# A change to a kernel

A Trainium2 kernel in raw Bass. Each change is traced through the code before it is run; then its result is given, and at the end why.

## The inputs

From the reference program:

~~~python
kernel_name = 'mk_flamingo_gated_d2_seqx_r8_c0b0f7'
~~~

The reference program's inputs, by name, type and shape:

~~~text
x: float32 [64, 64, 256]
ctx_512: float32 [64, 64, 64]
g_xattn: float32 [2]
g_ffn: float32 [2]
L0_ffn_gate_w: float32 [64, 256]
L0_ffn_gu_w: float32 [64, 128, 256]
L0_ffn_dp_w: float32 [64, 256, 64]
L0_ffn_sh_gate_w: float32 [64, 256]
L0_ffn_sh_up_w: float32 [64, 256]
L0_ffn_sh_down_w: float32 [256, 64]
L0_ffn_sh_gate1_w: float32 [1, 256]
L1_xattn_Wc: float32 [256, 256]
L1_xattn_bc: float32 [256]
L1_ffn_w_fc: float32 [1024, 256]
L1_ffn_w_proj: float32 [256, 1024]
~~~

## The kernel

This version passes the check below. Parts that the changes do not touch are left out, as marked.

~~~python
import numpy as np
import concourse.bass as bass
from concourse import mybir
ALU = mybir.AluOpType
ACT = mybir.ActivationFunctionType
AX = mybir.AxisListType
F32 = mybir.dt.float32
F16 = mybir.dt.float16
BF16 = mybir.dt.bfloat16
RMAX = bass.bass_isa.ReduceOp.max
P = 128
B, S, H = 64, 64, 256
C = 64
NT = B * S // P
G = 4
E, I = 64, 64
NPAIR = E // 2
CH = 512
NCH = B * S // CH
TPC = CH // P
KT = H // P
FF = 1024
NF = FF // P
PW = KT * 2 * P + H
SMW = 4 * 64
EPS = 1e-5
FP8_MAX = 448.0
GRID = float(2 ** 20)
FLOOR = 1.5 * 2.0 ** 14
LAST = (NT, NT + 2)
LAYERS = ((8, 8), (4, 16))
def const_columns():
    at, out = 0, {}
    for name, width in (("ident", P), ("mask0", 8), ("mask1", 4), ("neg0", 8), ("neg1", 4),
                        ("vmask0", 4 * C), ("vmask1", 2 * C), ("ones0", 4 * 8), ("ones1", 2 * 4)):
        out[name] = (at, width)
        at += width
    return out, at
# ... lines 39 to 42 left out
    def put(name, block):
        a, w = cols[name]
        t[:, a:a + w] = block.reshape(P, w)
    put("ident", np.eye(P))
    for layer, (nk, d) in enumerate(LAYERS):
# ... lines 48 to 55 left out
def selectors():
    r = np.arange(P)[:, None] % E
    return (r == np.arange(NPAIR * P)[None, :] // I).astype(np.float16)
def known(t):
    return isinstance(t, int)
def stand_alone(eng, side):
    eng.sem_inc(side, 1)
def inside(t):
    return not known(t) or 0 <= t < NT
def past(t, n):
    return not known(t) or t >= n
def sweep(eng, step, last):
    for t in range(-3, 4):
        step(t, t % 2)
    with eng.Fori(4, NT - 5, 2) as t:
        step(t, 0)
        step(t + 1, 1)
    for t in range(NT - 4, last + 1):
        step(t, t % 2)
def chunks(eng, body):
    body(0, False, True)
    with eng.Fori(1, NCH - 1) as c:
        body(c, True, True)
    body(NCH - 1, True, False)
def tiles(eng, n, body, tail=0):
    body(0, 0)
    body(1, 1)
    with eng.Fori(2, n - tail - 1, 2) as t:
        body(t, 0)
        body(t + 1, 1)
    for t in range(n - tail, n):
        body(t, t % 2)
def flamingo_block(nc, x_in, ctx, ctxT, gates, consts, sel_in, wpairs, wsmall, wshdown, wc_in, bc_in, wfc_in, wproj_in, out):
    sb = lambda name, shape, dt=F32: nc.alloc_sbuf_tensor(name, shape, dt)
# ... lines 90 to 94 left out
    WH = region[:, 0:NPAIR * PW].rearrange("p (n w) -> p n w", w=PW)
    WL = region[:, NPAIR * PW:2 * NPAIR * PW].rearrange("p (n w) -> p n w", w=PW)
    V = sb("V", [P, B, C])
    KH = sb("KH", [P, B, S], F16)
    KL = sb("KL", [P, B, S], F16)
    gate = sb("gate", [P, 4])
    tg = sb("tg", [P, 4])
# ... lines 102 to 107 left out
    AM, HM, FS = sb("AM", [P, NT]), sb("HM", [P, NCH * NF]), sb("FS", [P, 24])
# ... lines 109 to 132 left out
    XG = [carve([G, C + W0]) for _ in range(2)]
# ... lines 134 to 137 left out
    VD = [carve([2, 4 * W0]) for _ in range(2)]
    EX = [carve([512]) for _ in range(4)]
    PVS = carve([G, P])
    RC = carve([G, 8])
    ON = [carve([H]) for _ in range(2)]
# ... lines 143 to 145 left out
    ONT = [carve([KT, P]) for _ in range(2)]
    XD = [carve([H]) for _ in range(2)]
    used[0] = 0
    XN = carve([H])
    XNH, XNL = carve([KT, CH], F16), carve([KT, CH], F16)
    XCH, XCL = carve([KT, CH], F16), carve([KT, CH], F16)
    WNT, WCT = carve([CH], F16), carve([CH], F16)
    LG, MR, EXL, MK, WU = carve([E]), carve([E]), carve([E]), carve([E]), carve([E])
    WD = carve([2, E])
    V8, NV, SU, RI = carve([8]), carve([1]), carve([1]), carve([1])
    SL = [carve([CH]) for _ in range(2)]
    IN = [carve([CH]) for _ in range(2)]
    IH = [carve([CH], F16) for _ in range(3)]
    IL = [carve([CH], F16) for _ in range(3)]
    SG = carve([CH])
    DT = carve([KT, CH])
    sel = carve([NPAIR, P], F16)
    used[0] = 0
    R, HS, CC, UU = ([carve([CH]) for _ in range(4)] for _ in range(4))
    YO = [carve([H]) for _ in range(TPC)]
    CX = [arena[:, n * 2 * CH:(n + 1) * 2 * CH] for n in range(2)]
    UX = [arena[:, n * 2 * CH:(n + 1) * 2 * CH] for n in range(2, 4)]
    fr = region[:, :].bitcast(F32)
    XF = fr[:, 0:KT * NT * P].rearrange("p (k n) -> p k n", k=KT)
    WF = fr[:, 8192:8192 + KT * FF]
    WP = fr[:, 10240:10240 + NF * H]
    wc = fr[:, 22528:23040].rearrange("p (k h) -> p k h", k=KT)
    bc, bcg = fr[:, 23040:23296], fr[:, 23296:23552]
# ... lines 174 to 179 left out
    bank = [nc.alloc_psum_tensor(f"bank{n}", [P, 512], F32) for n in range(8)]
    def cv(name):
        a, w = cols[name]
        return cst[:, a:a + w]
# ... lines 184 to 186 left out
    FIRST = ((0, 8), (8, B))
# ... lines 188 to 192 left out
    side_v, side_s = sem("side_vector"), sem("side_sync")
    lnames = ("stats", "mv", "ve", "rs", "twice", "out")
    LNA = {n: sem("ln_" + n) for n in lnames}
    LND = {n: sem("lnd_" + n) for n in lnames}
# ... lines 197 to 199 left out
    A = [{n: sem(f"{n}{layer}") for n in names} for layer in range(2)]
    KF = region[:, NPAIR * PW * 2 - 2 * B * S:].bitcast(F32)
    smf = region[:, NPAIR * PW * 2 - 2 * B * S - 2 * (KT * SMW + H):NPAIR * PW * 2 - 2 * B * S].bitcast(F32)
    STAT_BASE = [0, NT, 2 * NT, 0]
    LNS = [LNA, LNA, LNA, LND]
    xv = x_in.rearrange("(n p) h -> p n h", p=P)
    ov = out.rearrange("(n p) h -> p n h", p=P)
    def tile_x(t):
        return x[:, bass.ds(t, 1), :].rearrange("p a h -> p (a h)") if not known(t) else x[:, t, :]
    def attention_shape(layer):
        nk, d = LAYERS[layer]
        return nk, d, nk // 2, C + nk, G * nk * S // 512, nk // 4
    mnames = ("tp_ready", "xt_hi", "xt_ready", "lg_ready", "lg_done", "v8_done", "mr_done", "nv_done", "ex_done", "mk_done",
              "wu_done", "ri_done", "wd_done", "wt_ready", "wt_hi", "wts_ready", "turned",
              "g_ready", "u_ready", "wb_ready", "sl_ready", "ut_done", "in_ready", "ih_ready", "il_ready", "dn_done",
              "z_ready", "sg_ready", "dt_ready", "ft_ready", "ft_done")
    M = {n: sem("m_" + n) for n in mnames}
    ST = NPAIR + 1
    fnames = ("tp_ready", "xf_ready", "am_done", "amx", "ams", "abs_ready", "c_done", "u_done", "x8_ready",
              "wam", "wamx", "was", "wabs", "wc_done", "wu_done", "w8_ready", "hm_done", "hmx",
              "hr", "fs", "h_ready", "r_ready", "hs_ready", "hc_done", "hu_done", "h8_ready", "y_ready", "y_done")
    F = {n: sem("f_" + n) for n in fnames}
    with nc.Block() as block:
        @block.sync
        def _(sp):
            sp.dma_start(cst[:, :], consts).then_inc(d_small, 16)
            sp.dma_start(x[:, 0:4, :], xv[:, 0:4, :]).then_inc(d_x[0], 16)
            for n, g in enumerate(gates):
                sp.dma_start(gate[:, 2 * n:2 * n + 2], g.rearrange("(a d) -> a d", a=1).to_broadcast([P, 2])).then_inc(d_small, 16)
            for part, (b0, b1) in enumerate(FIRST):
                for half in range(2):
# ... lines 231 to 239 left out
            with sp.Fori(2, NPAIR - 1, 2) as n:
                for j in range(2):
                    sp.wait_ge(wlo_done, n + j - 1)
                    stand_alone(sp, side_s)
                    sp.dma_start(stage[j], wpairs[:, bass.ds(n + j, 1), :].rearrange("p a w -> p (a w)")).then_inc(d_w, 16)
                    sp.wait_ge(d_w, 16 * (n + j + 1))
                    stand_alone(sp, side_s)
            sp.wait_ge(A[0]["x_done"], NT)
            sp.wait_ge(wlo_done, NPAIR)
            sp.dma_start(sel.rearrange("p n m -> p (n m)"), sel_in).then_inc(d_sel, 16)
            sp.wait_ge(M["dn_done"], NCH * ST)
            sp.dma_start(wc, wc_in).then_inc(d_late, 16)
            sp.dma_start(bc, bc_in.rearrange("(a d) -> a d", a=1).to_broadcast([P, H])).then_inc(d_late, 16)
            sp.dma_start(WF, wfc_in).then_inc(d_wf, 16)
            sp.dma_start(WP, wproj_in).then_inc(d_wp, 16)
            with sp.Fori(0, NCH) as c:
                for i in range(TPC):
                    sp.wait_ge(F["y_done"], c * TPC + i + 1)
                    stand_alone(sp, side_s)
                    sp.dma_start(ov[:, bass.ds(c * TPC + i, 1), :].rearrange("p a h -> p (a h)"), YO[i]).then_inc(stored[i], 16)
            for i in range(TPC):
                sp.wait_ge(stored[i], 16 * NCH)
        @block.gpsimd
        def _(pool):
# ... lines 264 to 268 left out
            def rstd(t, j, layer):
                n, l = STAT_BASE[layer] + t + 1, LNS[layer]
                pool.wait_ge(l["mv"], n)
                pool.tensor_tensor(ve[:, j, :], mv[:, j, 1:2], epsilon[:, :], ALU.add).then_inc(l["ve"], 1)
                pool.wait_ge(l["ve"], n)
                pool.tensor_tensor(rs[:, j, :], ve[:, j, :], neghalf[:, :], ALU.pow).then_inc(l["rs"], 1)
            def attention(layer, a):
                nk, d, npair, w, _, _ = attention_shape(layer)
                mask, neg = cv(f"mask{layer}"), cv(f"neg{layer}")
                vmask, ones = cv(f"vmask{layer}"), cv(f"ones{layer}")
# ... lines 279 to 282 left out
                for j in range(2):
                    for b in range(2):
                        pool.tensor_copy(VD[j][:, b, 0:npair * w].rearrange("p (n w) -> p n w", w=w)[:, :, C:w],
                                         ones.rearrange("p (n k) -> p n k", k=nk)).then_inc(a["vd_set"], 1)
                def diagonal(t, dst, keys, m, done):
                    for b in range(2):
                        pool.tensor_tensor(dst[:, b, 0:nk * S].rearrange("p (k t) -> p k t", k=nk),
                                           keys[:, bass.ds(t * 2 + b, 1), :].to_broadcast([P, nk, S]),
                                           m.unsqueeze(2).to_broadcast([P, nk, S]), ALU.mult).then_inc(done, 1)
                def step(t, j):
                    if layer == 1 and known(t) and t == -2:
                        pool.wait_ge(F["wam"], 2)
                        pool.partition_all_reduce(FS[:, 4:6], FS[:, 1:3], P, RMAX).then_inc(F["wamx"], 1)
                    if inside(t + 2):
                        if past(t, 0):
                            pool.wait_ge(a["sc_ready"], (t + 1) * 2 * (nk // 4))
                        if layer == 0 and known(t) and t in (-2, 2):
                            pool.wait_ge(kv_ready, 1 if t < 0 else 2)
# ... lines 301 to 306 left out
                    if inside(t + 2):
# ... lines 308 to 310 left out
                        for b in range(2):
                            pool.tensor_tensor(VD[j][:, b, 0:npair * w].rearrange("p (n w) -> p n w", w=w)[:, :, 0:C],
                                               V[:, bass.ds((t + 2) * 2 + b, 1), :].to_broadcast([P, npair, C]),
                                               vmask.rearrange("p (n c) -> p n c", c=C), ALU.mult).then_inc(a["vd_ready"], 1)
                sweep(pool, step, LAST[layer])
            attention(0, A[0])
            def low(n, s):
                pool.wait_ge(M["ih_ready"], n)
                pool.tensor_tensor(IL[s % 3], IN[s % 2], IH[s % 3], ALU.subtract).then_inc(M["il_ready"], 1)
            for t in range(TPC):
                rstd(t, t % 2, 1)
            def chunk(c, back, ahead):
                for s in range(ST):
                    low(c * ST + s + 1, s)
                    if ahead and s % 8 == 0 and s < NPAIR:
                        i = s // 8
                        rstd((c + 1) * TPC + i, i % 2, 1)
# ... lines 328 to 331 left out
            def rounded_x(c, j):
                pool.wait_ge(F["u_done"], c + 1)
                pool.tensor_tensor(X8[:, :, bass.ds(c * CH, CH)], UX[j].rearrange("p (k t) -> p k t", k=KT),
                                   CX[j].rearrange("p (k t) -> p k t", k=KT), ALU.subtract).then_inc(F["x8_ready"], 1)
# ... lines 336 to 338 left out
            def rounded(c, j):
                if past(c, 2):
                    pool.wait_ge(F["y_ready"], (c - 1) * TPC)
                for f in range(NF):
                    pool.wait_ge(F["hu_done"], c * NF + f + 1)
                    pool.tensor_tensor(H8[j][:, f, :], UU[f % 4], CC[f % 4], ALU.subtract).then_inc(F["h8_ready"], 1)
            tiles(pool, NCH, rounded)
        @block.scalar
        def _(act):
            act.wait_ge(d_small, 16 * 3)
            act.activation(tg[:, :], gate[:, :], ACT.Tanh).then_inc(tanh_done, 1)
            for part, (b0, b1) in enumerate(FIRST):
                act.wait_ge(d_kt[part], 32)
                act.copy(KH[:, b0:b1, :].rearrange("p b t -> p (b t)"), KF[:, b0 * S:b1 * S]).then_inc(kt_hi, 1)
            def attention(layer, a):
                nk, d, npair, w, nmx, nsc = attention_shape(layer)
                def exps(t, j, u):
                    n = t * 2 * nsc + u
                    back = 4 // (2 * nsc)
                    if past(t, back):
                        act.wait_ge(a["pv_ready"], t - back + 1)
                    act.wait_ge(a["sc_ready"], n + 1)
                    act.activation(EX[(u + (0 if nsc == 2 else 2 * j)) % 4], bank[4 + u % 2][:, :], ACT.Exp,
                                   scale=d ** -0.5).then_inc(a["ex_ready"], 1)
                def step(t, j):
                    if inside(t):
                        for u in range(nsc):
                            exps(t, j, u)
                    if layer == 1 and known(t) and -1 <= t < 3:
                        n = t + 1
                        act.wait_ge(F["was"], 3)
                        if n >= 2:
                            act.wait_ge(F["w8_ready"], n - 1)
                        src = (WF, WP)[n // 2][:, (n % 2) * 2 * CH:(n % 2 + 1) * 2 * CH]
                        act.activation(CW8[n % 2], src, ACT.Abs, scale=FS[:, 18 + n // 2:19 + n // 2]).then_inc(F["wabs"], 1)
                    if layer == 0 and inside(t):
                        act.wait_ge(d_w, 16 * (t + 1))
                        act.copy(WH[:, bass.ds(t, 1), :].rearrange("p a w -> p (a w)"), stage[j]).then_inc(whi_done, 1)
                    if inside(t):
                        for u in range(nsc, 2 * nsc):
                            exps(t, j, u)
                    if layer == 1 and inside(t - 1):
                        act.wait_ge(a["ont_ready"], t)
                        act.copy(ONT[1 - j], bank[7][:, 0:H].rearrange("p (k t) -> p k t", k=KT)).then_inc(a["onts_ready"], 1)
                    if inside(t + 2):
                        if past(t, 0):
                            act.wait_ge(a["sc_ready"], (t + 1) * 2 * nsc)
                        act.wait_ge(a["t1_ready"], t + 3)
                        act.copy(Q1[j], bank[0][:, :].rearrange("p (g s) -> p g s", g=G)).then_inc(a["q_hi"], 1)
                    if inside(t + 1):
                        act.wait_ge(a["t2_ready"], t + 2)
                        act.copy(Q2[1 - j][0:w], bank[1][0:w, :].rearrange("p (g s) -> p g s", g=G)).then_inc(a["q2_ready"], 1)
                    if inside(t):
                        act.wait_ge(a["pv_ready"], t + 1)
                        if past(t, 1):
                            act.wait_ge(a["ot_ready"], t)
                        act.copy(PVS[0:w].rearrange("p g (b s) -> p g b s", b=2),
                                 bank[6][0:w, :].rearrange("p (b g s) -> p g b s", b=2, g=G)).then_inc(a["pvs_ready"], 1)
                    if layer == 1 and inside(t - 3):
                        act.wait_ge(F["tp_ready"], t - 2)
                        act.copy(XF[:, :, bass.ds((t - 3) * P, P)], bank[0][:, 0:H].rearrange("p (k t) -> p k t", k=KT)).then_inc(F["xf_ready"], 1)
                sweep(act, step, LAST[layer])
            attention(0, A[0])
            def prep(t, i):
                cols_i = slice(i * P, (i + 1) * P)
                def turn():
                    act.wait_ge(M["tp_ready"], t + 1)
                    act.copy(XNH[:, :, cols_i], bank[7][:, 0:H].rearrange("p (k t) -> p k t", k=KT)).then_inc(M["xt_hi"], 1)
                def exp():
                    act.wait_ge(M["nv_done"], t + 1)
                    act.activation(EXL, LG, ACT.Exp, bias=NV).then_inc(M["ex_done"], 1)
                def weights():
                    act.wait_ge(M["wt_ready"], t + 1)
                    act.copy(WNT[:, cols_i], bank[7][:, 0:P]).then_inc(M["wt_hi"], 1)
                return turn, exp, weights
            act.wait_ge(A[0]["x_done"], NT)
            for t in range(TPC):
                for part in prep(t, t):
                    part()
            def chunk(c, back, ahead):
                base = c * ST
                def silu(s):
                    rows = P if s < NPAIR else I
                    act.wait_ge(M["g_ready"], base + s + 1)
                    if back or s >= 2:
                        act.wait_ge(M["in_ready"], base + max(s - 1, 0))
                    act.activation(SL[s % 2][0:rows, :], bank[s % 2][0:rows, :], ACT.Silu).then_inc(M["sl_ready"], 1)
                def high(s):
                    rows = P if s < NPAIR else I
                    act.wait_ge(M["in_ready"], base + s + 1)
                    if back or s >= 3:
                        act.wait_ge(M["dn_done"], base + s - 2)
                    act.copy(IH[s % 3][0:rows, :], IN[s % 2][0:rows, :]).then_inc(M["ih_ready"], 1)
                for s in range(ST):
                    if s == NPAIR:
# ... lines 434 to 450 left out
                for k in range(KT):
                    act.mul(DT[:, k, :], bank[5 + k][:, :], tg[:, 2:3]).then_inc(M["dt_ready"], 1)
            chunks(act, chunk)
            attention(1, A[1])
            act.wait_ge(F["ams"], 4)
            act.wait_ge(F["xf_ready"], NT)
            def magnitudes(c, j):
                if past(c, 2):
                    act.wait_ge(F["x8_ready"], c - 1)
                act.activation(CX[j].rearrange("p (k t) -> p k t", k=KT), XF[:, :, bass.ds(c * CH, CH)], ACT.Abs,
                               scale=FS[:, 17:18]).then_inc(F["abs_ready"], 1)
# ... lines 462 to 464 left out
                def square(f):
                    n = c * NF + f
                    act.wait_ge(F["r_ready"], n + 1)
                    if past(c, 1) or f >= 4:
                        act.wait_ge(F["hu_done"], n - 3)
                    act.activation(HS[f % 4], R[f % 4], ACT.Square).then_inc(F["hs_ready"], 1)
# ... lines 471 to 480 left out
        def _(dve):
            def low_keys(part):
                b0, b1 = FIRST[part]
                dve.wait_ge(kt_hi, part + 1)
                dve.tensor_tensor(KL[0:C, b0:b1, :].rearrange("p b t -> p (b t)"), KF[0:C, b0 * S:b1 * S],
                                  KH[0:C, b0:b1, :].rearrange("p b t -> p (b t)"), ALU.subtract).then_inc(kv_ready, 1)
            def small_halves():
                dve.wait_ge(d_wsm, 32)
                dve.tensor_copy(small_h[:, :, :].rearrange("p k w -> p (k w)"), smf[:, 0:KT * SMW]).then_inc(sm_hi, 1)
                dve.tensor_copy(shd_h[:, :], smf[0:I, KT * SMW:KT * SMW + H]).then_inc(sm_hi, 1)
                dve.wait_ge(sm_hi, 2)
                dve.tensor_tensor(small_l[:, :, :].rearrange("p k w -> p (k w)"), smf[:, 0:KT * SMW],
                                  small_h[:, :, :].rearrange("p k w -> p (k w)"), ALU.subtract).then_inc(sm_ready, 1)
                dve.tensor_tensor(shd_l[:, :], smf[0:I, KT * SMW:KT * SMW + H], shd_h[:, :], ALU.subtract).then_inc(sm_ready, 1)
            def stats(t, j, layer):
                n, l = STAT_BASE[layer] + t + 1, LNS[layer]
                dve.bn_stats(st[:, j, :], tile_x(t)).then_inc(l["stats"], 1)
                dve.wait_ge(l["stats"], n)
                stand_alone(dve, side_v)
                dve.bn_aggr(mv[:, j, :], st[:, j, :]).then_inc(l["mv"], 1)
            def norm(t, j, layer, dst, src):
                l = LNS[layer]
                dve.wait_ge(l["rs"], STAT_BASE[layer] + t + 1)
                for d in dst[:-1]:
                    dve.tensor_scalar(d, src, mv[:, j, 0:1], rs[:, j, :], ALU.subtract, ALU.mult).then_inc(l["twice"], 1)
                dve.tensor_scalar(dst[-1], src, mv[:, j, 0:1], rs[:, j, :], ALU.subtract, ALU.mult).then_inc(l["out"], 1)
            def biggest(dst, src, done):
                dve.tensor_reduce(dst, src, AX.X, ALU.max, apply_absolute_value=True).then_inc(done, 1)
            def weight_scales(t):
# ... lines 510 to 514 left out
                else:
                    dve.wait_ge(F["wamx"], 1)
                    dve.tensor_scalar(FS[:, 9:11], FS[:, 4:6], 1.0 / FP8_MAX, 1e-6, ALU.mult, ALU.max).then_inc(F["was"], 1)
                    dve.wait_ge(F["was"], 1)
                    dve.reciprocal(FS[:, 12:14], FS[:, 9:11]).then_inc(F["was"], 1)
                    dve.wait_ge(F["was"], 2)
                    dve.tensor_scalar(FS[:, 18:20], FS[:, 12:14], GRID, None, ALU.mult).then_inc(F["was"], 1)
            def quantise(src, inv, cc, uu, n, kind):
                dve.wait_ge(F[{"w": "wabs", "": "abs_ready"}[kind]], n + 1)
                dve.tensor_scalar(cc, cc, FLOOR, None, ALU.max).then_inc(F[kind + "c_done"], 1)
                dve.wait_ge(F[kind + "c_done"], n + 1)
                dve.scalar_tensor_tensor(uu, src, inv, cc, ALU.mult, ALU.add).then_inc(F[kind + "u_done"], 1)
            def attention(layer, a):
                nk, d, npair, w, nmx, nsc = attention_shape(layer)
                gpu = G // nmx
                ln = 0 if layer == 0 else 2
                if layer == 0:
                    low_keys(0)
                    dve.wait_ge(tanh_done, 1)
                else:
                    dve.wait_ge(M["ft_done"], NT)
                    dve.wait_ge(d_late, 16 * 2)
                    dve.tensor_scalar(bcg, bc, tg[:, 1:2], None, ALU.mult).then_inc(bcg_done, 1)
                    dve.wait_ge(bcg_done, 1)
                def heads(ap):
                    return ap.rearrange("p (k g d) -> p g k d", g=G, d=d)
                def maxima(t, j, u):
                    n = t * nmx + u + 1
                    dve.wait_ge(a["mx_ready"], n)
                    dve.tensor_reduce(XG[j][:, u * gpu:(u + 1) * gpu, 2 * C:C + w],
                                      bank[2 + u % 2][:, :].rearrange("p (g k t) -> p g k t", g=gpu, t=S),
                                      AX.X, ALU.max).then_inc(a["mx_done"], 1)
                def step(t, j):
                    if layer == 1 and known(t) and t in (-3, -1):
                        weight_scales(t)
                    if inside(t + 1):
                        for u in range(nmx // 2):
                            maxima(t + 1, 1 - j, u)
                    if inside(t - 1):
                        o = bank[7][:, 0:G * w].rearrange("p (g w) -> p g w", g=G)
                        dve.wait_ge(a["ot_ready"], t)
                        dve.reciprocal(RC[:, :, 0:nk], o[:, :, C:w]).then_inc(a["rc_done"], 1)
                        dve.wait_ge(a["rc_done"], t)
                        if layer == 1 and past(t, 3):
                            dve.wait_ge(a["ont_ready"], t - 2)
                        for g in range(G):
                            dve.tensor_tensor(heads(ON[1 - j])[:, g], o[:, g, 0:C].rearrange("p (k d) -> p k d", d=d),
                                              RC[:, g, 0:nk].unsqueeze(2).to_broadcast([P, nk, d]), ALU.mult).then_inc(a["on_ready"], 1)
                    if layer == 1 and inside(t - 2):
                        stats(t - 2, 2 + j, 3)
                    if inside(t + 3):
                        if layer == 0 and known(t) and t == -3:
                            dve.wait_ge(d_x[0], 16)
                        if layer == 0 and known(t) and t == 1:
                            dve.wait_ge(d_x[1], 16)
                        stats(t + 3, 1 - j, ln)
                    if inside(t - 1) and layer == 0:
                        dve.wait_ge(a["on_ready"], G * t)
                        dve.scalar_tensor_tensor(tile_x(t - 1), ON[1 - j], tg[:, 0:1], tile_x(t - 1), ALU.mult, ALU.add).then_inc(a["x_done"], 1)
                    if inside(t + 1):
                        for u in range(nmx // 2, nmx):
                            maxima(t + 1, 1 - j, u)
                    if layer == 0 and inside(t):
                        dve.wait_ge(whi_done, t + 1)
                        dve.tensor_tensor(WL[:, bass.ds(t, 1), :].rearrange("p a w -> p (a w)"), stage[j],
                                          WH[:, bass.ds(t, 1), :].rearrange("p a w -> p (a w)"), ALU.subtract).then_inc(wlo_done, 1)
                    if inside(t + 2):
                        dve.wait_ge(a["q_hi"], t + 3)
                        dve.tensor_tensor(Q1[j][C:P], bank[0][C:P, :].rearrange("p (g s) -> p g s", g=G),
                                          Q1[j][C:P], ALU.subtract).then_inc(a["q_ready"], 1)
                    if inside(t - 1) and layer == 1:
                        dve.wait_ge(a["y_ready"], t)
                        dve.scalar_tensor_tensor(tile_x(t - 1), bank[7][:, 0:H], tg[:, 1:2], tile_x(t - 1), ALU.mult, ALU.add).then_inc(a["y_read"], 1)
                        dve.wait_ge(a["y_read"], t)
                        dve.tensor_tensor(tile_x(t - 1), tile_x(t - 1), bcg, ALU.add).then_inc(a["x_done"], 1)
                    if inside(t + 3):
                        if past(t, -1):
                            dve.wait_ge(a["t2_ready"], t + 2)
                        norm(t + 3, 1 - j, ln, [XG[1 - j][:, :, r * C:(r + 1) * C].rearrange("p g (k d) -> p g k d", d=d) for r in range(2)],
                             heads(tile_x(t + 3)))
                    if layer == 1 and inside(t - 2):
                        if past(t, 4):
                            dve.wait_ge(F["tp_ready"], t - 3)
                        norm(t - 2, 2 + j, 3, [XD[j]], tile_x(t - 2))
                        dve.wait_ge(LND["out"], t - 1)
                        dve.tensor_reduce(AM[:, bass.ds(t - 2, 1)], XD[j], AX.X, ALU.max, apply_absolute_value=True).then_inc(F["am_done"], 1)
                    if layer == 1 and known(t) and 0 <= t < 4:
                        src = (WF, WP)[t // 2][:, (t % 2) * 2 * CH:(t % 2 + 1) * 2 * CH]
                        dst = (WF8, WP8)[t // 2].rearrange("p k f -> p (k f)")[:, (t % 2) * 2 * CH:(t % 2 + 1) * 2 * CH]
                        quantise(src, FS[:, 12 + t // 2:13 + t // 2], CW8[t % 2], UW8[t % 2], t, "w")
                        dve.wait_ge(F["wu_done"], t + 1)
                        dve.tensor_tensor(dst, UW8[t % 2], CW8[t % 2], ALU.subtract).then_inc(F["w8_ready"], 1)
                    if layer == 0 and known(t) and t == 0:
                        low_keys(1)
                        small_halves()
                sweep(dve, step, LAST[layer])
            attention(0, A[0])
            dve.wait_ge(A[0]["x_done"], NT)
            dve.wait_ge(wlo_done, NPAIR)
            def prep(t, i):
                cols_i = slice(i * P, (i + 1) * P)
                def measure():
                    stats(t, i % 2, 1)
                def normalise():
                    if past(t, 1):
                        dve.wait_ge(M["tp_ready"], t)
                    norm(t, i % 2, 1, [XN], tile_x(t))
                def turn():
                    dve.wait_ge(M["xt_hi"], t + 1)
                    dve.tensor_tensor(XNL[:, :, cols_i], bank[7][:, 0:H].rearrange("p (k t) -> p k t", k=KT),
                                      XNH[:, :, cols_i], ALU.subtract).then_inc(M["xt_ready"], 1)
                def route():
                    dve.wait_ge(M["lg_ready"], t + 1)
                    dve.tensor_copy(LG, bank[7][:, 0:E]).then_inc(M["lg_done"], 1)
                    dve.wait_ge(M["lg_done"], t + 1)
                    stand_alone(dve, side_v)
                    dve.max(V8, LG).then_inc(M["v8_done"], 1)
                    dve.wait_ge(M["v8_done"], t + 1)
                    dve.tensor_scalar(NV, V8[:, 0:1], -1.0, None, ALU.mult).then_inc(M["nv_done"], 1)
                    dve.match_replace(MR, V8, LG, -3.0e38).then_inc(M["mr_done"], 1)
                    dve.wait_ge(M["mr_done"], t + 1)
                    dve.tensor_tensor(MK, MR, LG, ALU.not_equal).then_inc(M["mk_done"], 1)
                def weigh():
                    dve.wait_ge(M["mk_done"], t + 1)
                    dve.wait_ge(M["ex_done"], t + 1)
                    dve.tensor_tensor(WU, EXL, MK, ALU.mult).then_inc(M["wu_done"], 1)
                    dve.wait_ge(M["wu_done"], 3 * t + 1)
                    dve.tensor_reduce(SU, WU, AX.X, ALU.add).then_inc(M["wu_done"], 1)
                    dve.wait_ge(M["wu_done"], 3 * t + 2)
                    dve.reciprocal(RI, SU).then_inc(M["wu_done"], 1)
                    dve.wait_ge(M["wu_done"], 3 * t + 3)
                    dve.tensor_scalar(WD, WU.unsqueeze(1).to_broadcast([P, 2, E]), RI, None, ALU.mult).then_inc(M["wd_done"], 1)
                def weights():
                    dve.wait_ge(M["wt_hi"], t + 1)
                    dve.tensor_tensor(WNT[E:P, cols_i], bank[7][E:P, 0:P], WNT[E:P, cols_i], ALU.subtract).then_inc(M["wts_ready"], 1)
                return measure, normalise, turn, route, weigh, weights
            def hand_over(c):
                if not (known(c) and c == 0):
                    dve.wait_ge(M["u_ready"], c * ST)
                dve.wait_ge(M["wts_ready"], (c + 1) * TPC)
                dve.wait_ge(M["xt_ready"], (c + 1) * TPC)
                dve.tensor_copy(XCH.rearrange("p k t -> p (k t)"), XNH.rearrange("p k t -> p (k t)")).then_inc(M["turned"], 1)
                dve.tensor_copy(XCL.rearrange("p k t -> p (k t)"), XNL.rearrange("p k t -> p (k t)")).then_inc(M["turned"], 1)
                dve.tensor_copy(WCT, WNT).then_inc(M["turned"], 1)
# ... lines 659 to 662 left out
            def hand_back(t):
                dve.wait_ge(M["ft_ready"], t + 1)
                dve.tensor_tensor(tile_x(t), tile_x(t), bank[7][:, 0:H], ALU.add).then_inc(M["ft_done"], 1)
            def chunk(c, back, ahead):
                base = c * ST
                for s in range(ST):
# ... lines 669 to 671 left out
                    dve.tensor_tensor(SL[s % 2][0:rows, :], bank[2 + s % 2][0:rows, :], SL[s % 2][0:rows, :],
                                      ALU.mult).then_inc(M["ut_done"], 1)
                    dve.wait_ge(M["ut_done"], base + s + 1)
                    if back or s >= 2:
# ... lines 676 to 679 left out
                    else:
                        dve.wait_ge(M["sg_ready"], c + 1)
                        w = SG[0:I, :]
                    dve.tensor_tensor(IN[s % 2][0:rows, :], SL[s % 2][0:rows, :], w, ALU.mult).then_inc(M["in_ready"], 1)
                    i, at = s // 8, s % 8
                    if back and at == 2:
# ... lines 686 to 700 left out
            dve.wait_ge(F["amx"], 1)
            dve.tensor_scalar(FS[:, 8:9], FS[:, 3:4], 1.0 / FP8_MAX, 1e-6, ALU.mult, ALU.max).then_inc(F["ams"], 1)
            dve.wait_ge(F["ams"], 1)
            dve.reciprocal(FS[:, 11:12], FS[:, 8:9]).then_inc(F["ams"], 1)
            dve.wait_ge(F["ams"], 2)
            dve.tensor_scalar(FS[:, 17:18], FS[:, 11:12], GRID, None, ALU.mult).then_inc(F["ams"], 1)
            dve.tensor_tensor(FS[:, 16:17], FS[:, 8:9], FS[:, 9:10], ALU.mult).then_inc(F["ams"], 1)
            dve.wait_ge(F["ams"], 4)
            def round_x(c, j):
                both = lambda ap: ap.rearrange("p (k t) -> p k t", k=KT)
                if past(c, 2):
                    dve.wait_ge(F["x8_ready"], c - 1)
                quantise(XF[:, :, bass.ds(c * CH, CH)], FS[:, 11:12], both(CX[j]), both(UX[j]), c, "")
            def first_pass(c, j):
                if not known(c) or c + 1 < NCH:
                    round_x(c + 1, 1 - j)
                for f in range(NF):
                    dve.wait_ge(F["h_ready"], c * NF + f + 1)
                    dve.tensor_reduce(HM[:, bass.ds(c * NF + f, 1)], bank[f % 4][:, :], AX.X, ALU.max).then_inc(F["hm_done"], 1)
# ... lines 720 to 723 left out
            dve.wait_ge(F["hmx"], 1)
            dve.tensor_scalar(FS[:, 20:21], FS[:, 7:8], 0.0, FS[:, 16:17], ALU.max, ALU.mult).then_inc(F["ams"], 1)
            dve.wait_ge(F["ams"], 5)
            dve.tensor_tensor(FS[:, 21:22], FS[:, 20:21], FS[:, 20:21], ALU.mult).then_inc(F["ams"], 1)
            dve.wait_ge(F["ams"], 6)
            dve.tensor_scalar(FS[:, 20:21], FS[:, 21:22], 1.0 / FP8_MAX, 1e-6, ALU.mult, ALU.max).then_inc(F["ams"], 1)
            dve.wait_ge(F["ams"], 7)
            dve.reciprocal(FS[:, 21:22], FS[:, 20:21]).then_inc(F["ams"], 1)
            dve.tensor_scalar(FS[:, 23:24], FS[:, 20:21], FS[:, 10:11], tg[:, 3:4], ALU.mult, ALU.mult).then_inc(F["ams"], 1)
            dve.wait_ge(F["ams"], 9)
            dve.tensor_scalar(FS[:, 22:23], FS[:, 21:22], GRID, None, ALU.mult).then_inc(F["fs"], 1)
            dve.wait_ge(F["fs"], 1)
            def rounding(c, j):
                for f in range(NF):
                    n = c * NF + f
                    dve.wait_ge(F["hs_ready"], n + 1)
                    if past(c, 1) or f >= 4:
                        dve.wait_ge(F["h8_ready"], n - 3)
                    dve.tensor_scalar(CC[f % 4], HS[f % 4], FS[:, 22:23], FLOOR, ALU.mult, ALU.max).then_inc(F["hc_done"], 1)
                    dve.wait_ge(F["hc_done"], n + 1)
                    dve.scalar_tensor_tensor(UU[f % 4], HS[f % 4], FS[:, 21:22], CC[f % 4],
                                             ALU.mult, ALU.add).then_inc(F["hu_done"], 1)
                if past(c, 1):
                    finish(c - 1)
            def finish(c):
                for i in range(TPC):
                    n = c * TPC + i
                    dve.wait_ge(F["y_ready"], n + 1)
                    if past(c, 1):
                        dve.wait_ge(stored[i], 16 * c)
                    dve.scalar_tensor_tensor(YO[i], bank[4 + i][:, 0:H], FS[:, 23:24], tile_x(n), ALU.mult, ALU.add).then_inc(F["y_done"], 1)
            tiles(dve, NCH, rounding)
            finish(NCH - 1)
        @block.tensor
        def _(pe):
            def attention(layer, a):
                nk, d, npair, w, nmx, nsc = attention_shape(layer)
                gpu = G // nmx
                if layer == 0:
                    pe.wait_ge(d_small, 16 * 3)
                else:
                    pe.wait_ge(M["ft_done"], NT)
                ln = STAT_BASE[0 if layer == 0 else 2]
                def maxima(t, j, u):
                    n = t * nmx + u
                    if past(t, 1) or u >= 2:
                        pe.wait_ge(a["mx_done"], n - 1)
                    for g in range(gpu):
                        for b in range(2):
                            mm = pe.matmul(bank[2 + u % 2][b * S:(b + 1) * S, g * nk * S:(g + 1) * nk * S],
                                           Q1[j][:, u * gpu + g, b * S:(b + 1) * S], KD1[j][:, b, 0:nk * S],
                                           start=True, stop=True)
                    mm.then_inc(a["mx_ready"], 1)
                def scores(t, j, u):
                    n = t * 2 * nsc + u
                    if past(t, 1) or u >= 2:
                        pe.wait_ge(a["ex_ready"], n - 1)
                    b, first = u // nsc, 2 * (u % nsc)
                    for p in range(2):
                        o = bank[4 + u % 2][:, p * 256:(p + 1) * 256]
                        kc = slice((first + p) * P, (first + p + 1) * P)
                        pe.matmul(o, KD1[j][:, b, kc], Q1[j][:, :, b * S:(b + 1) * S], start=True, stop=False)
                        mm = pe.matmul(o, KD2[j][0:w, b, kc], Q2[j][0:w, :, b * S:(b + 1) * S], start=False, stop=True)
                    mm.then_inc(a["sc_ready"], 1)
                def values(t, j, b):
                    if b == 0:
                        pe.wait_ge(a["vd_ready"], 2 * t + 2)
                        if past(t, 1):
                            pe.wait_ge(a["pvs_ready"], t)
                    pe.wait_ge(a["ex_ready"], t * 2 * nsc + (b + 1) * nsc)
                    for p in range(npair):
                        e = EX[(b * nsc + p // 2 + (0 if nsc == 2 else 2 * j)) % 4]
                        mm = pe.matmul(bank[6][0:w, b * 256:(b + 1) * 256], VD[j][:, b, p * w:(p + 1) * w],
                                       e[:, (p % 2) * 256:(p % 2 + 1) * 256], start=(p == 0), stop=(p == npair - 1))
                    if b == 1:
                        mm.then_inc(a["pv_ready"], 1)
                def step(t, j):
                    if inside(t + 1):
                        pe.wait_ge(a["q_ready"], t + 2)
                        pe.wait_ge(a["kd_ready"], 2 * (t + 2))
                        for u in range(nmx // 2):
                            maxima(t + 1, 1 - j, u)
                    if inside(t):
                        pe.wait_ge(a["q2_ready"], t + 1)
                        pe.wait_ge(a["kl_ready"], 2 * (t + 1))
                        for u in range(nsc):
                            scores(t, j, u)
                    if inside(t - 1):
                        pe.wait_ge(a["pvs_ready"], t)
                        if past(t, 2):
                            pe.wait_ge(a["on_ready"], G * (t - 1))
                            if layer == 1:
                                pe.wait_ge(a["y_read"], t - 1)
                        for g in range(G):
                            mm = pe.transpose(bank[7][:, g * w:(g + 1) * w],
                                              PVS[0:w, g, :], ident[0:w, 0:w])
                        mm.then_inc(a["ot_ready"], 1)
                    if inside(t):
                        for u in range(nsc, 2 * nsc):
                            scores(t, j, u)
                    if inside(t + 1):
                        for u in range(nmx // 2, nmx):
                            maxima(t + 1, 1 - j, u)
                    if inside(t + 2):
                        pe.wait_ge(LNA["out"], ln + t + 3)
                        if past(t, -1):
                            pe.wait_ge(a["q_ready"], t + 2)
                        if layer == 1 and past(t, 4):
                            pe.wait_ge(F["xf_ready"], t - 3)
                        for g in range(G):
                            mm = pe.transpose(bank[0][:, g * P:(g + 1) * P],
                                              XG[j][:, g, 0:2 * C], ident)
                        mm.then_inc(a["t1_ready"], 1)
                    if inside(t - 1) and layer == 1:
                        pe.wait_ge(a["on_ready"], G * t)
                        for k in range(KT):
                            mm = pe.transpose(bank[7][:, k * P:(k + 1) * P], ON[1 - j][:, k * P:(k + 1) * P], ident)
                        mm.then_inc(a["ont_ready"], 1)
                    if inside(t):
                        values(t, j, 0)
                    if inside(t - 1) and layer == 1:
                        pe.wait_ge(a["onts_ready"], t)
                        for k in range(KT):
                            mm = pe.matmul(bank[7][:, 0:H], ONT[1 - j][:, k, :], wc[:, k, :], start=(k == 0), stop=(k == KT - 1))
                        mm.then_inc(a["y_ready"], 1)
                    if inside(t + 1):
                        pe.wait_ge(a["mx_done"], (t + 2) * nmx)
                        if past(t, 0):
                            pe.wait_ge(a["q2_ready"], t + 1)
                        for g in range(G):
                            mm = pe.transpose(bank[1][0:w, g * P:(g + 1) * P], XG[1 - j][:, g, C:C + w], ident)
                        mm.then_inc(a["t2_ready"], 1)
                    if inside(t):
                        values(t, j, 1)
                    if layer == 1 and inside(t - 3):
                        pe.wait_ge(LND["out"], t - 2)
                        pe.wait_ge(a["q_ready"], min(t + 3, NT) if known(t) else t + 3)
                        if past(t, 4):
                            pe.wait_ge(F["xf_ready"], t - 3)
                        for k in range(KT):
                            mm = pe.transpose(bank[0][:, k * P:(k + 1) * P], XD[1 - j][:, k * P:(k + 1) * P], ident)
                        mm.then_inc(F["tp_ready"], 1)
                if layer == 1:
                    pe.wait_ge(d_late, 16 * 2)
                pe.wait_ge(A[layer]["vd_set"], 4)
                sweep(pe, step, LAST[layer])
            attention(0, A[0])
            def prep(t, i):
                def turn(after):
                    pe.wait_ge(LNA["out"], STAT_BASE[1] + t + 1)
                    after()
                    for k in range(KT):
                        mm = pe.transpose(bank[7][:, k * P:(k + 1) * P], XN[:, k * P:(k + 1) * P], ident)
                    mm.then_inc(M["tp_ready"], 1)
                def logits():
                    pe.wait_ge(M["xt_ready"], t + 1)
                    n = 0
                    for k in range(KT):
                        for xx, ww in ((XNH, small_h), (XNH, small_l), (XNL, small_h)):
                            mm = pe.matmul(bank[7][:, 0:E], xx[:, k, i * P:(i + 1) * P], ww[:, k, 0:E], start=(n == 0), stop=(n == 3 * KT - 1))
                            n += 1
                    mm.then_inc(M["lg_ready"], 1)
                def weights():
                    pe.wait_ge(M["wd_done"], t + 1)
                    pe.transpose(bank[7][:, 0:P], WD.rearrange("p a e -> p (a e)"), ident).then_inc(M["wt_ready"], 1)
                return turn, logits, weights
            pe.wait_ge(A[0]["x_done"], NT)
            pe.wait_ge(sm_ready, 2)
            pe.wait_ge(d_sel, 16)
# ... lines 893 to 901 left out
                def into(o, wh, wl, m0, rows):
                    n = 0
                    for k in range(KT):
                        for ww, xx in ((wh, XCH), (wl, XCH), (wh, XCL)):
                            mm = pe.matmul(o, ww(k), xx[:, k, :], start=(n == 0), stop=(n == 3 * KT - 1))
                            n += 1
                    return mm
# ... lines 909 to 943 left out
                def turn_back(t, i):
                    if i == 0:
                        pe.wait_ge(M["dt_ready"], KT * c)
                    for k in range(KT):
                        mm = pe.transpose(bank[7][:, k * P:(k + 1) * P], DT[:, k, i * P:(i + 1) * P], ident)
                    mm.then_inc(M["ft_ready"], 1)
# ... lines 950 to 986 left out
            def hidden(c, f, free):
                if past(c, 1) or f >= 4:
                    pe.wait_ge(free, c * NF + f - 3)
                for k in range(KT):
                    mm = pe.matmul(bank[f % 4][:, :], WF8[:, k, f * P:(f + 1) * P], X8[:, k, bass.ds(c * CH, CH)],
                                   start=(k == 0), stop=(k == KT - 1))
                mm.then_inc(F["h_ready"], 1)
            def first_pass(c, j):
                pe.wait_ge(F["x8_ready"], c + 1)
                for f in range(NF):
                    hidden(c, f, F["hm_done"])
            def project(c, j):
                pe.wait_ge(F["h8_ready"], (c + 1) * NF)
                for i in range(TPC):
                    if past(c, 1):
                        pe.wait_ge(F["y_done"], c * TPC + i - 3)
                    for f in range(NF):
                        mm = pe.matmul(bank[4 + i][:, 0:H], H8[j][:, f, i * P:(i + 1) * P], WP8[:, f, :], start=(f == 0), stop=(f == NF - 1))
                    mm.then_inc(F["y_ready"], 1)
            def second_pass(c, j):
                for f in range(NF):
                    hidden(c, f, F["r_ready"])
                if past(c, 1):
                    project(c - 1, 1 - j)
# ... lines 1011 to 1014 left out
def kernel(**inputs):
# ... lines 1016 to 1019 left out
    def by_k(w):
        return w.T.reshape(KT, P, -1).transpose(1, 0, 2)
# ... lines 1022 to 1025 left out
    arrays = {
# ... lines 1027 to 1035 left out
        "wshdown": a["L0_ffn_sh_down_w"].T,
        "wc": by_k(a["L1_xattn_Wc"]),
        "bc": a["L1_xattn_bc"],
        "wfc": by_k(a["L1_ffn_w_fc"]).reshape(P, KT * FF),
# ... lines 1040 to 1043 left out
    for name, v in arrays.items():
        v = np.ascontiguousarray(v)
        data[f"in_{name}"] = v
        args[name] = nc.dram_tensor(f"in_{name}", v.shape, mybir.dt.from_np(v.dtype), kind="ExternalInput").ap()
    out = nc.dram_tensor("out", (B * S, H), F32, kind="ExternalOutput").ap()
# ... lines 1049 to 1053 left out
~~~

## The check

Each version is built for the chip and then run in the instruction-level simulator with its race detector on. The run must end, and the outputs must be finite and agree with the reference within bounds. A version can fail by a data race, a semaphore race, a deadlock, NaN or inf, wrong values, a read of memory that it has not written, or a refusal by the build. The simulator fills memory that was never written with NaN and refuses most reads of bytes that still belong to an earlier tile. The race detector takes semaphore waits and drains, with what follows from them, as order. Queue order serves between TensorE's matmuls and transposes, except in the row-tile case below; on another engine it does not order a compute instruction's write after an earlier compute instruction's read, whatever the distance. It also counts as data races, when nothing orders them, two engines on one PSUM bank and 32-partition quadrant, reads included; two matmuls from different row tiles of one tiling mode into one bank and quadrant; and two Pool instructions in which different Q7 cores both read or both write the same 16 partitions, the cores being counted from each operand's start partition. A wait on an engine's compute instruction covers its earlier compute instructions. Most reads of SBUF or PSUM bytes last written under another tensor's name are refused, padding included.

## Change 1, to the kernel above

~~~diff
--- before.py
+++ after.py
@@ -377,14 +377,14 @@
                     if inside(t):
                         for u in range(nsc, 2 * nsc):
                             exps(t, j, u)
-                    if layer == 1 and inside(t - 1):
-                        act.wait_ge(a["ont_ready"], t)
-                        act.copy(ONT[1 - j], bank[7][:, 0:H].rearrange("p (k t) -> p k t", k=KT)).then_inc(a["onts_ready"], 1)
                     if inside(t + 2):
                         if past(t, 0):
                             act.wait_ge(a["sc_ready"], (t + 1) * 2 * nsc)
                         act.wait_ge(a["t1_ready"], t + 3)
                         act.copy(Q1[j], bank[0][:, :].rearrange("p (g s) -> p g s", g=G)).then_inc(a["q_hi"], 1)
+                    if layer == 1 and inside(t - 1):
+                        act.wait_ge(a["ont_ready"], t)
+                        act.copy(ONT[1 - j], bank[7][:, 0:H].rearrange("p (k t) -> p k t", k=KT)).then_inc(a["onts_ready"], 1)
                     if inside(t + 1):
                         act.wait_ge(a["t2_ready"], t + 2)
                         act.copy(Q2[1 - j][0:w], bank[1][0:w, :].rearrange("p (g s) -> p g s", g=G)).then_inc(a["q2_ready"], 1)
@@ -557,9 +557,8 @@
                         dve.wait_ge(a["rc_done"], t)
                         if layer == 1 and past(t, 3):
                             dve.wait_ge(a["ont_ready"], t - 2)
-                        for g in range(G):
-                            dve.tensor_tensor(heads(ON[1 - j])[:, g], o[:, g, 0:C].rearrange("p (k d) -> p k d", d=d),
-                                              RC[:, g, 0:nk].unsqueeze(2).to_broadcast([P, nk, d]), ALU.mult).then_inc(a["on_ready"], 1)
+                        dve.tensor_tensor(heads(ON[1 - j]), o[:, :, 0:C].rearrange("p g (k d) -> p g k d", d=d),
+                                          RC[:, :, 0:nk].unsqueeze(3).to_broadcast([P, G, nk, d]), ALU.mult).then_inc(a["on_ready"], 1)
                     if layer == 1 and inside(t - 2):
                         stats(t - 2, 2 + j, 3)
                     if inside(t + 3):
@@ -569,7 +568,7 @@
                             dve.wait_ge(d_x[1], 16)
                         stats(t + 3, 1 - j, ln)
                     if inside(t - 1) and layer == 0:
-                        dve.wait_ge(a["on_ready"], G * t)
+                        dve.wait_ge(a["on_ready"], t)
                         dve.scalar_tensor_tensor(tile_x(t - 1), ON[1 - j], tg[:, 0:1], tile_x(t - 1), ALU.mult, ALU.add).then_inc(a["x_done"], 1)
                     if inside(t + 1):
                         for u in range(nmx // 2, nmx):
@@ -582,11 +581,6 @@
                         dve.wait_ge(a["q_hi"], t + 3)
                         dve.tensor_tensor(Q1[j][C:P], bank[0][C:P, :].rearrange("p (g s) -> p g s", g=G),
                                           Q1[j][C:P], ALU.subtract).then_inc(a["q_ready"], 1)
-                    if inside(t - 1) and layer == 1:
-                        dve.wait_ge(a["y_ready"], t)
-                        dve.scalar_tensor_tensor(tile_x(t - 1), bank[7][:, 0:H], tg[:, 1:2], tile_x(t - 1), ALU.mult, ALU.add).then_inc(a["y_read"], 1)
-                        dve.wait_ge(a["y_read"], t)
-                        dve.tensor_tensor(tile_x(t - 1), tile_x(t - 1), bcg, ALU.add).then_inc(a["x_done"], 1)
                     if inside(t + 3):
                         if past(t, -1):
                             dve.wait_ge(a["t2_ready"], t + 2)
@@ -598,6 +592,11 @@
                         norm(t - 2, 2 + j, 3, [XD[j]], tile_x(t - 2))
                         dve.wait_ge(LND["out"], t - 1)
                         dve.tensor_reduce(AM[:, bass.ds(t - 2, 1)], XD[j], AX.X, ALU.max, apply_absolute_value=True).then_inc(F["am_done"], 1)
+                    if inside(t - 1) and layer == 1:
+                        dve.wait_ge(a["y_ready"], t)
+                        dve.scalar_tensor_tensor(tile_x(t - 1), bank[7][:, 0:H], tg[:, 1:2], tile_x(t - 1), ALU.mult, ALU.add).then_inc(a["y_read"], 1)
+                        dve.wait_ge(a["y_read"], t)
+                        dve.tensor_tensor(tile_x(t - 1), tile_x(t - 1), bcg, ALU.add).then_inc(a["x_done"], 1)
                     if layer == 1 and known(t) and 0 <= t < 4:
                         src = (WF, WP)[t // 2][:, (t % 2) * 2 * CH:(t % 2 + 1) * 2 * CH]
                         dst = (WF8, WP8)[t // 2].rearrange("p k f -> p (k f)")[:, (t % 2) * 2 * CH:(t % 2 + 1) * 2 * CH]
@@ -811,7 +810,7 @@
                     if inside(t - 1):
                         pe.wait_ge(a["pvs_ready"], t)
                         if past(t, 2):
-                            pe.wait_ge(a["on_ready"], G * (t - 1))
+                            pe.wait_ge(a["on_ready"], t - 1)
                             if layer == 1:
                                 pe.wait_ge(a["y_read"], t - 1)
                         for g in range(G):
@@ -834,18 +833,13 @@
                             mm = pe.transpose(bank[0][:, g * P:(g + 1) * P],
                                               XG[j][:, g, 0:2 * C], ident)
                         mm.then_inc(a["t1_ready"], 1)
+                    if inside(t):
+                        values(t, j, 0)
                     if inside(t - 1) and layer == 1:
-                        pe.wait_ge(a["on_ready"], G * t)
+                        pe.wait_ge(a["on_ready"], t)
                         for k in range(KT):
                             mm = pe.transpose(bank[7][:, k * P:(k + 1) * P], ON[1 - j][:, k * P:(k + 1) * P], ident)
                         mm.then_inc(a["ont_ready"], 1)
-                    if inside(t):
-                        values(t, j, 0)
-                    if inside(t - 1) and layer == 1:
-                        pe.wait_ge(a["onts_ready"], t)
-                        for k in range(KT):
-                            mm = pe.matmul(bank[7][:, 0:H], ONT[1 - j][:, k, :], wc[:, k, :], start=(k == 0), stop=(k == KT - 1))
-                        mm.then_inc(a["y_ready"], 1)
                     if inside(t + 1):
                         pe.wait_ge(a["mx_done"], (t + 2) * nmx)
                         if past(t, 0):
@@ -855,6 +849,11 @@
                         mm.then_inc(a["t2_ready"], 1)
                     if inside(t):
                         values(t, j, 1)
+                    if inside(t - 1) and layer == 1:
+                        pe.wait_ge(a["onts_ready"], t)
+                        for k in range(KT):
+                            mm = pe.matmul(bank[7][:, 0:H], ONT[1 - j][:, k, :], wc[:, k, :], start=(k == 0), stop=(k == KT - 1))
+                        mm.then_inc(a["y_ready"], 1)
                     if layer == 1 and inside(t - 3):
                         pe.wait_ge(LND["out"], t - 2)
                         pe.wait_ge(a["q_ready"], min(t + 3, NT) if known(t) else t + 3)
~~~

### Trace

1. The hunks in order:
   - ACT step: the `ONT` copy (bank 7, `onts_ready`) moves after the `Q1` copy.
   - DVE: four per-`g` multiplies into `ON` become one, so `on_ready` rises 1 per tile instead of 4.
   - DVE layer 0: the wait becomes `on_ready` >= t.
   - DVE layer 1: the y update of `tile_x(t - 1)` (`y_ready`, `y_read`, `x_done`) moves from before `norm(t + 3)` to after the `norm(t - 2)`/`AM` block.
   - PE: the `on_ready` waits become t-1 and t. `values(t, j, 0)` moves before the `ON` transposes, and the y matmuls move after `values(t, j, 1)`.

2. Operands of the merged multiply. Output `heads(ON[1 - j])` has free axes g, k, d, 256 elements in all. Input 0 is `o[:, :, 0:C]`, bank 7, with g step w (72 or 68). Input 1 is `RC[:, :, 0:nk]` with d step 0. Each needs three free dims at most, and the Trainium skill's VectorE operand page gives the tensor-tensor layout three 3-D patterns. Only one input is in PSUM. Layer 0 covers 4x8x8 and layer 1 covers 4x4x16, both 256. The operands stand.

3. Counts of `on_ready`. Step t (t >= 1) adds 1 for tile t-1, so after step t the value is t. The layer 0 DVE wait t, the PE transpose wait t and the PE reuse wait t-1 all match; at t=33 nothing asks for more than 32. No printed user keeps the factor G.

4. Does the new order deadlock in layer 1 at a middle step, t=10?
   - PE issues t1, values 0, then waits `on_ready` >= 10. DVE raises it after `ot_ready` 10, which PE issued earlier in the step.
   - ACT takes `t1_ready` 13, then `ont_ready` 10, then `t2_ready` 12. PE issues these in the same order.
   - PE t2 waits `mx_done` 24, from DVE maxima of tile 11, which come before any DVE wait on t2 or y.
   - PE y waits `onts_ready` 10, already reachable. DVE reaches `y_ready` 10 after norm 13 (`t2_ready` 12) and norm 8.
   No cycle appears.

5. Bank 7. The `ON` transposes follow `on_ready` t, which covers DVE's reads of `o`. The y matmuls follow `onts_ready` t, which covers ACT's read. The next `ot` transposes wait `y_read` t-1 at step t. The bank stays exclusive between engines.

6. Buffers `ON` and `RC`. Rewriting `ON[1 - j]` in layer 1 waits `ont_ready` >= t-2, which covers the transposes that read that buffer. In layer 0 the earlier `scalar_tensor_tensor` read lies before the reciprocal, covered by `rc_done` >= t. `RC` is rewritten at step t+1, after DVE has waited `y_read` t in layer 1 or `on_ready` t in layer 0, so the multiply has ended.

7. The moved y update writes `tile_x(t - 1)`; who reads it next? `stats(t - 2, 2 + j, 3)` one step later, through `bn_stats(st[:, j, :], tile_x(t))`. What orders the final `tensor_tensor(tile_x(t - 1), tile_x(t - 1), bcg, ALU.add)` before that read? The `y_read` wait precedes the add and does not cover it. At t=10 the add on tile 9 ends step 10. Step 11 issues the reciprocal and waits `rc_done` >= 11, which covers everything earlier on DVE, so `stats(9)` is ordered.

8. The tail. NT=32 and `LAST[1]` = 34, so the sweep runs steps 28 to 34 unrolled.
   - Step 32: `inside(31)` holds. DVE does norm 30, waits `LND["out"]` >= 31, reduces into `AM`, waits `y_ready` 32, waits `y_read` 32, then adds `bcg` into tile 31, incrementing `x_done`.
   - Step 33: `inside(34)` is false, so no maxima. `inside(t - 1)` = `inside(32)` is false, so no `rc_done` wait. `inside(31)` holds, so `stats(31, ...)` issues `bn_stats` on tile 31 at once.
   No DVE wait lies between that add and this read; the wait on `l["stats"]` comes only after `bn_stats`. The DVE step is printed whole here.

9. Was this pair ordered before? Yes: the add stood before `norm(30)` in step 32, and `dve.wait_ge(LND["out"], t - 1)` after that norm covered it. The move put the add behind this wait. The Trainium skill's VectorE page says the pipeline drain does not make a same-engine read after write safe, and the check accepts only waits or drains as order on this engine.

10. Weighing: counts, banks and the multiply hold, and no deadlock shows. The DVE write of tile 31 of `x` and the following `bn_stats` read are unordered on every schedule. The version is expected to fail with a data race on `x` at layer 1, step 33.

Verdict before the run: it fails with a data race (chance of passing: 6 in 100).

### Result

The version failed with a data race.

~~~text
RaceCondition: Single-core race (core 0)
READ(x) without proper synchronization with prior op WRITE(x) which is DVE instruction #1948, but this READ is only synchronized with DVE instructions through #1947.
Prior Instruction I-4821 : DVE TensorTensor wait:S[y_read1]>=32 out=[dt.float32@x_set+7936:[[8192, 128], [1, 256]]] in=[dt.float32@x_set+7936:[[8192, 128], [1, 256]], dt.float32@region_set+23296:[[24576, 128], [1, 256]]] op=AluOpType.add  update:S[x_done1]++1
Current Instruction I-4822 : DVE BNStats out=[dt.float32@st_set+18:[[24, 128], [1, 6]]] in=[dt.float32@x_set+7936:[[8192, 128], [1, 256]]]  update:S[lnd_stats]++1
~~~

## Trying a fix

Step 8 found this fault. The unsynchronized prior WRITE, #1948 (I-4821), is its `bcg` add on tile 31 (offset 7936 = 31 x 256); I-4822 is the step 33 `bn_stats`. A repair must supply a wait on `x_done` before that read; placed at `stats(t - 2, ...)`, it guards every tile.

~~~diff
--- before.py
+++ after.py
@@ -561,4 +561,6 @@
                                           RC[:, :, 0:nk].unsqueeze(3).to_broadcast([P, G, nk, d]), ALU.mult).then_inc(a["on_ready"], 1)
                     if layer == 1 and inside(t - 2):
+                        dve.wait_ge(a["x_done"], t - 1)
+                        stand_alone(dve, side_v)
                         stats(t - 2, 2 + j, 3)
                     if inside(t + 3):
~~~

The add on tile t-2 brings `x_done` to t-1 in the step before, so the wait is reachable without another engine and orders the read; at step 33 it asks for 32. The `stand_alone` follows the form already used before `bn_aggr` for waits with a loop variable. Remaining risk lies in a later race in steps 33 and 34 or the left-out tail, which the first failure hid; no printed line suggests one. Chance of passing: 90 in 100.

The patched version passed the check.

The run confirms that the patched version passes the check; it was not run on a chip. The patch cures the fault and keeps every hunk. Through step 32 the `rc_done` wait already covers the previous add, so the new wait adds order only at step 33. "A repair must supply a wait on `x_done` before that read" is too strong: the y update could also return before `norm(t - 2, ...)`, whose increment the `LND["out"]` wait counts.

## Why change 1 failed

The check's rule decides: on DVE, only waits or drains, with what follows from them, order a read after a write. Before the change, `dve.wait_ge(LND["out"], t - 1)` came after the add and covered it. The Trainium skill's VectorE page agrees that the pipeline drain is no fence, but its measured cases are a tail read and a scalar operand; harm to this full-width `bn_stats` on a chip is unsettled.

The trace in hindsight. The trace's forecast was right, and by the right cause. Steps 7 to 9 decided it: step 7 found the wait that covers the add in a middle trip, step 8 found it absent in the tail, and step 9 named the lost cover. Step 4's "No cycle appears" leans on Pool's calls of `rstd`, which likely lie in left-out lines. The patched version keeps the merged multiply, the new `on_ready` counts and the moved PE and ACT blocks, and the check reported no fault in them together; no run tested one of them alone.

To carry over. When a write with readers on its own engine, other than TensorE, is moved below a wait that covered it, find before each reader a wait or drain that covers the write in its new place, and check the unrolled tail steps in which guarded blocks, and their waits, drop out.
